# A change to a kernel

A Trainium2 kernel in raw Bass. Each change is traced through the code before it is run; then its result is given, and at the end why.

## The inputs

From the reference program:

~~~python
kernel_name = 'mk_gnn_preln_d4_gnn_r8_953ea3'
~~~

The reference program's inputs, by name, type and shape:

~~~text
x: float32 [12500, 16]
src: int32 [400000]
dst: int32 [400000]
edge_attr_8: float32 [400000, 8]
node_vec1: float32 [12500, 1]
L0_gnn_W1: float32 [16, 96]
L0_gnn_a_src1: float32 [3, 32]
L0_gnn_a_dst1: float32 [3, 32]
L0_gnn_b1: float32 [96]
L0_gnn_W2: float32 [96, 32]
L0_gnn_a_src2: float32 [1, 32]
L0_gnn_a_dst2: float32 [1, 32]
L0_gnn_b2: float32 [32]
L0_gnn_Wf: float32 [32, 16]
L0_gnn_bf: float32 [16]
L1_gnn_W1: float32 [64, 32]
L1_gnn_b1: float32 [64]
L1_gnn_W2: float32 [16, 64]
L1_gnn_b2: float32 [16]
L2_gnn_W_msg_tp: float32 [16, 8, 16]
L2_gnn_W_msg_lin: float32 [16, 16]
L2_gnn_W_upd_tp: float32 [16, 16, 16]
L2_gnn_W_upd_lin: float32 [16, 16]
L3_gnn_pre_w1: float32 [16, 256]
L3_gnn_pre_b1: float32 [256]
L3_gnn_pre_w2: float32 [256, 256]
L3_gnn_pre_b2: float32 [256]
L3_gnn_conv_w: float32 [256, 256]
L3_gnn_conv_b: float32 [256]
L3_gnn_post_w1: float32 [512, 256]
L3_gnn_post_b1: float32 [256]
L3_gnn_post_w2: float32 [256, 16]
L3_gnn_post_b2: float32 [16]
~~~

## The kernel

This version passes the check below. Parts that the changes do not touch are left out, as marked.

~~~python
from contextlib import ExitStack
import concourse.bass as bass
from concourse import mybir
# ... lines 4 to 9 stand in the diff
ds = bass.ds
P = 128
N = 12500
E = 400000
D = 16
EP = E // P
NT = -(-N // P)
NP = NT * P
CH = 125
NCH = EP // CH
SUB = 25
FULL = N // NT
REST = N - FULL * NT
BIG = 1e30
HID = 256
ACCS = 5
MT2 = 40
# ... lines 27 to 32 stand in the diff
    return ap.to_broadcast(shape)
class Chain:
    def __init__(self, eng, sem, base=0):
        self.eng, self.sem, self.base, self.n = eng, sem, base, 0
# ... lines 37 to 40 left out
def chunks(eng, count, peel, body, ring=2, tail=0):
    assert (count - peel - tail) % ring == 0
    for k in range(peel):
        body(k, k % ring)
    with eng.Fori(0, (count - peel - tail) // ring) as i:
        for j in range(ring):
            body(i * ring + (peel + j), (peel + j) % ring)
    for k in range(count - tail, count):
        body(k, k % ring)
def held(eng, *values):
    return [v if isinstance(v, int) else eng.snap(v) for v in values]
def first(k, n):
    return isinstance(k, int) and k < n
class Kernel:
# ... lines 55 to 58 left out
    def sb(self, name, shape, dt=F32, ctx=None):
        self.uid += 1
        return (ctx or self.ctx).enter_context(self.nc.sbuf_tensor(f"{name}_{self.uid}", shape, dt))
    def ps(self, name, shape, ctx):
        self.uid += 1
        return ctx.enter_context(self.nc.psum_tensor(f"{name}_{self.uid}", shape, F32))
    def sem(self, name, ctx):
        self.uid += 1
        s = ctx.enter_context(self.nc.semaphore(f"{name}_{self.uid}"))
        if s.num in self.sem_seen:
            self.sem_old.append(s)
        self.sem_seen.add(s.num)
        return s
# ... lines 72 to 80 left out
    def dram(self, name, shape, dt=F32):
        return self.nc.dram_tensor(name, shape, dt, kind="Internal").ap()
    def setup(self):
        nc, t = self.nc, self.t
        sb = self.sb
# ... lines 86 to 92 stand in the diff
        self.end_i = sb("end_i", [P, NT], I32)
        self.start_i = sb("start_i", [P, NT], I32)
# ... lines 95 to 101 left out
        self.tail = sb("last_rows", [P, HID])
        self.counts = sb("counts", [P, NT])
        self.order_w = sb("order_weights", [P, 3])
# ... lines 105 to 110 stand in the diff
        self.acc_pe = self.dram("acc_matmul", (NP, D))
        self.acc = [self.dram(f"acc{i}", (NP + P, D)) for i in range(ACCS)]
        with ExitStack() as c:
# ... lines 114 to 121 left out
            s_in, s_dve, s_pool, s_pe = (self.sem(x, c) for x in ("loaded", "dve_done", "pool_done", "pe_done"))
            s_z, s_x, s_samp, s_prep = (self.sem(x, c) for x in ("zeroed", "x_loaded", "samples_written", "prepared"))
# ... lines 124 to 129 stand in the diff
                def _(sp):
                    sp.dma_start(dsti[:], t["dst"].rearrange("(p c) -> p c", p=P)).then_inc(s_in, 16)
                    sp.dma_start(self.sidx[:], t["src"].rearrange("(p c) -> p c", p=P)).then_inc(s_in, 16)
                    sp.wait_ge(s_dve, 2)
# ... lines 134 to 152 left out
                def _(v):
                    v.memset(self.X[:], 0.0).then_inc(s_dve, 1)
                    v.memset(zer[:], 0.0).then_inc(s_dve, 1)
                    v.wait_ge(s_in, 32)
# ... lines 157 to 163 stand in the diff
                    v.wait_ge(s_pool, 5)
# ... lines 165 to 170 stand in the diff
                    pe.wait_ge(s_dve, 3)
                    pe.matmul(pq[:, 0:P], bcast(dstf[:, 0:1], [P, P]), self.ident[:], start=True, stop=True)
                    pe.matmul(pq[:, P:2 * P], bcast(dstf[:, EP - 1:EP], [P, P]), self.ident[:], start=True, stop=True).then_inc(s_pe, 1)
# ... lines 174 to 177 left out
            part = sb("part", [P, NT + 1], F32, c)
# ... lines 179 to 185 left out
            pos = sb("pos", [P, NT], F32, c)
# ... lines 187 to 192 stand in the diff
            wm, wb = sb("column_masks", [P, 3], F32, c), sb("powers", [P, 4], F32, c)
            wi = sb("power_bits", [P, 2], I32, c)
            with self.block() as block:
# ... lines 196 to 275 left out
                def _(pe):
# ... lines 277 to 294 stand in the diff
                    for s in range(3):
# ... lines 296 to 337 left out
    def linear(self, X, K, W, M, Y, bias=None, add=False):
        nc = self.nc
        C, GT = {16: (7, 14), 32: (2, 14), 48: (2, 2)}.get(K, (1, 7))
        groups, turns = NT // GT, GT // C
        KC, MC = C * K, C * M
# ... lines 343 to 417 left out
    def table(self, T, width, tab, starts=None, col=0, w=0):
# ... lines 419 to 435 left out
    def fixup(self, rows, W, tail, heads=0):
# ... lines 437 to 445 left out
            M = sb("maxima", [P, 1 + P])
            T = sb("scratch", [P, P])
            U = sb("scratch2", [P, P])
            neg = sb("neg", [P, P])
# ... lines 450 to 452 left out
            B = ps("back", [P, 4, P])
# ... lines 454 to 537 left out
    def node_rows(self, rows, R, Y):
        nc = self.nc
        with ExitStack() as c:
            s_g = self.dsem("node_rows")
            with self.block() as block:
                @block.gpsimd
                def _(g):
                    for i in range(NT):
# ... lines 546 to 566 stand in the diff
            PR = sb("products", [P, F, CH])
            OUT = [sb(f"scanned{b}", [P, CH, R]) for b in range(2)]
            D0 = sb("first_dst_rows", [P, WT])
            s_ix = [sem(f"index_in{b}") for b in range(2)]
            s_st = [sem(f"starts_in{b}") for b in range(2)]
            s_g = [self.dsem(f"gathered{b}") for b in range(2)]
            s_o = [sem(f"rows_out{b}") for b in range(2)]
            s_used, s_v, s_e, s_x, s_done, s_pass = (sem(x) for x in (
# ... lines 575 to 579 left out
            HG, HR, HC = 5, 4, 60
# ... lines 581 to 587 left out
            OL = [sb(f"low_onehot{b}", [P, HG, P], BF16) for b in range(HR)]
            OH = [sb(f"high_onehot{b}", [P, HG, NT], BF16) for b in range(HR)]
# ... lines 590 to 625 stand in the diff
                        w(v.tensor_copy(lowf, low))
                        w(v.tensor_scalar(low, idx, 7, None, ALU.logical_shift_right))
                        w(v.tensor_copy(highf, low))
                    def onehots(ob, a):
                        v.tensor_tensor(OL[ob][:], bcast(io[:].unsqueeze(1), [P, HG, P]),
                                        bcast(LOf[:, a:a + HG].unsqueeze(2), [P, HG, P]), ALU.is_equal)
                        v.tensor_tensor(OH[ob][:], bcast(io[:, 0:NT].unsqueeze(1), [P, HG, NT]),
                                        bcast(HIf[:, a:a + HG].unsqueeze(2), [P, HG, NT]), ALU.is_equal).then_inc(s_oh, 1)
                    if part == 0:
                        each = lambda t: t[:].rearrange("p (k c) -> p k c", c=HG)
                        src_bits(w0, self.sidx[:].rearrange("p (k c) -> p k c", c=CH)[:, :, 2 * HC:CH], each(LO), each(LOf), each(HIf))
                        for q in range(EARLY):
# ... lines 638 to 654 stand in the diff
                        w(v.tensor_copy(ST[0][:, 0, :], D0[:, ad_col:ad_col + heads]) if first(k, 1) else
                          v.tensor_copy(M[:, :, 0:1], last_m[:].unsqueeze(2)))
                        for h in range(heads):
# ... lines 658 to 664 stand in the diff
                        if first(k, 1):
                            v.tensor_copy(M[:, :, 0:1], last_m[:].unsqueeze(2))
                        for h in range(heads):
                            ins = v.tensor_tensor_scan(M[:, h, 1:1 + CH], ng, EE[:, h, :], last_m[:, h:h + 1], ALU.add, ALU.max)
                        w(ins)
                        w(v.tensor_tensor(XD[:], M[:, :, 0:CH], bcast(ng.unsqueeze(1), [P, heads, CH]), ALU.add))
# ... lines 671 to 680 stand in the diff
                            for f in range(F + 1):
# ... lines 682 to 720 stand in the diff
                    @block.vector
                    def _(v):
                        v.tensor_copy(self.counts[:], hp[:, 0:NT]).then_inc(s1, 1)
            else:
                cT = sb("counts_T", [P, P])
                hd = self.dram("src_degree", (NP,))
                s1, s2, s3, s4 = (sem(x) for x in ("counts_ready", "counts_turned", "counts_out", "counts_in"))
                with self.block() as block:
                    @block.vector
                    def _(v):
                        v.tensor_tensor(self.counts[:], self.counts[:], hp[:, 0:NT], ALU.add).then_inc(s1, 1)
                        v.wait_ge(s2, 1)
                        v.tensor_copy(cT[0:NT, :], hp[0:NT, P:2 * P]).then_inc(s1, 1)
# ... lines 734 to 738 left out
                    def _(sp):
                        sp.wait_ge(s1, 2)
                        sp.dma_start(hd.rearrange("(a b) -> a b", b=P), cT[0:NT, :]).then_inc(s3, 16)
                        sp.wait_ge(s3, 16)
# ... lines 743 to 748 stand in the diff
# ... lines 749 to 753 left out
            x = sb("exps", [P, 2, NT, heads])
# ... lines 755 to 800 left out
    def layer0(self):
        nc, t = self.nc, self.t
        F2 = 32
        with ExitStack() as c:
# ... lines 805 to 844 left out
            S1 = sb("S1", [P, NT, 3 * D])
            with ExitStack() as c2:
# ... lines 847 to 850 left out
                with self.block() as block:
                    @block.vector
                    def _(v):
                        v.tensor_copy(T1[:, :, 0:3], Y[:, :, 0:3])
# ... lines 855 to 861 stand in the diff
            S2 = S1[:].rearrange("p t f -> p (t f)")[:, 0:NT * F2].rearrange("p (t f) -> p t f", f=F2)
            with ExitStack() as c2:
                T2 = self.sb("T2", [P, NT, F2 + 2], F32, c2)
                with ExitStack() as c3:
                    Y1 = self.sb("Y1", [P, NT, 96], F32, c3)
                    self.linear(S1, 3 * D, W1b[:], 96, Y1, bias=b1[:])
# ... lines 868 to 874 stand in the diff
                @block.vector
                def _(v):
                    v.tensor_tensor(S2, S2, bcast(b2[:].unsqueeze(1), [P, NT, F2]), ALU.add).then_inc(s_b, 1)
# ... lines 878 to 885 left out
        sb, sem = (lambda n, s, d=F32: self.sb(n, s, d, c)), (lambda n: self.sem(n, c))
# ... lines 887 to 893 left out
        o.s_eq, o.s_sum, o.s_sv, o.s_ixs, o.s_chunk, o.s_pass, o.s_sp = (sem(x) for x in (
            "equality_ready", "sums_ready", "sums_copied", "sum_rows_ready", "chunk_added", "pool_passed", "rows_passed"))
# ... lines 896 to 901 left out
        at, used = held(sp, k * CH + j * o.width * ACCS, k * o.sums + self.row_groups(o, j - 2))
# ... lines 903 to 905 left out
        src = self.src_rows.rearrange("(o c) p -> o c p", o=1)[:, ds(at, n * ACCS), :]
# ... lines 907 to 916 left out
        j, at = g // o.width, g % o.width * ACCS
# ... lines 918 to 924 left out
    def tile_buffers(self, c, o, mt, onehot, lanes=2):
        sb, sem = (lambda n, s, d=F32: self.sb(n, s, d, c)), (lambda n: self.sem(n, c))
        o.mt, o.OW, o.ring, o.lanes = mt, onehot, len(onehot), lanes
        o.LOI = sb("src_bits", [P, mt], I32)
        o.LO = [sb(f"src_row{b}", [P, mt]) for b in range(2)]
        o.H8 = sb("src_lane", [P, mt])
# ... lines 931 to 941 left out
    def src_bits(self, v, w, o, src, b):
        w(v.tensor_copy(o.LOI[:], src))
        w(v.tensor_scalar(o.LOI[:], o.LOI[:], 7, None, ALU.bitwise_and))
        w(v.tensor_copy(o.H8[:], o.LOI[:]))
        w(v.tensor_copy(o.LOI[:], src))
        w(v.tensor_scalar(o.LOI[:], o.LOI[:], 3, None, ALU.logical_shift_right))
        w(v.tensor_copy(o.LO[b][:], o.LOI[:]))
    def lanes(self, v, w, o):
        w(v.tensor_tensor(o.E8[:], bcast(self.iota_f[:, 0:8].unsqueeze(1), [P, o.mt, 8]),
                          bcast(o.H8[:].unsqueeze(2), [P, o.mt, 8]), ALU.is_equal))
# ... lines 952 to 981 left out
        for part in range(PARTS):
# ... lines 983 to 1038 left out
    def sum_accumulators(self, A, parts, clear, rows=None, Y=None):
# ... lines 1040 to 1154 left out
    def sheaf_edges(self, rows, W1z, W2b, b1, b2):
# ... lines 1156 to 1159 left out
        with ExitStack() as c:
# ... lines 1161 to 1169 left out
            Q = sb("products", [P, CH, 2 * D])
# ... lines 1171 to 1213 left out
            with self.block() as block:
                @block.sync
                def _(sp):
                    def load(k, b):
                        at, before, last = held(sp, k * CH, k - 1, k * 1)
                        if not first(k, 2):
                            sp.wait_ge(s_used, before)
                        sp.dma_start(IX[b][:], srcv[:, ds(at, CH)]).then_inc(s_ix[b], 16)
                        if not first(k, 1):
                            sp.wait_ge(s_stu, last)
                        sp.dma_start(ST[:], stv[:, ds(at, CH), :]).then_inc(s_st, 16)
                    def step(k, b):
                        for j in range(o.loads):
                            if j == 2 and not (isinstance(k, int) and k == NCH - 1):
                                load(k + 1, 1 - b)
                            self.rows_in(sp, o, k, b, j)
# ... lines 1230 to 1352 left out
                def _(v):
# ... lines 1354 to 1361 left out
                    def compute(k, b):
# ... lines 1363 to 1373 left out
                        for f in range(D):
                            ins = v.tensor_tensor_scan(XY[:, 0:CH, D + f], sm, ST[:, :, 1 + f], DL[1 - b][:, f:f + 1], ALU.mult, ALU.add)
# ... lines 1376 to 1382 stand in the diff
                        self.src_bits(v, w, o, srcc[:, SC:CH], b)
                        w(v.tensor_scalar(o.LN[b][:], o.LO[b][:], -1.0, None, ALU.mult))
                        v.sem_inc(o.s_lo, 1)
# ... lines 1386 to 1459 left out
    def layer2(self):
# ... lines 1461 to 1463 left out
        with ExitStack() as c:
# ... lines 1465 to 1491 left out
            with ExitStack() as c2:
                A = self.sb("src_sums", [P, NT, D], F32, c2)
                B = self.sb("messages", [P, NT, D], F32, c2)
                OP = self.sb("outer", [P, NT, P], F32, c2)
# ... lines 1496 to 1521 left out
    def message_edges(self, Wm, NE_):
        nc = self.nc
        W = D + 1
        norm = (D * NE_) ** -0.5
        with ExitStack() as c:
# ... lines 1527 to 1532 stand in the diff
            D0 = sb("first_dst_rows", [P, W])
# ... lines 1534 to 1548 left out
            s_used, s_v, s_pm, s_t, s_pt, s_m, s_ms = (sem(x) for x in (
                "inputs_used", "dve_chain", "outer_ready", "transposed", "transposed_copied", "message_ready", "message_copied"))
            s_d0 = self.dsem("first_dst_in")
            GR, GS = -(-CH // 4), o.sums
# ... lines 1553 to 1558 stand in the diff
                def _(sp):
                    def load(k, b, used):
                        at, before = held(sp, k * CH, used)
                        if not first(k, 2):
                            sp.wait_ge(s_used, before)
# ... lines 1564 to 1569 stand in the diff
                                load(k + 1, 1 - b, k * 1)
                            self.rows_in(sp, o, k, b, j)
# ... lines 1572 to 1607 left out
                    def products(k, b):
                        for s in range(GR + 1):
                            if s < GR:
                                transposes(k, b, s)
                            if s >= 1:
                                second(k, b, s - 1)
                            for g in range(GS):
                                if need[g] + 2 == s:
                                    sums(k, g)
                            if s >= 1 and not first(k, 1):
                                for i in tiles[s - 1]:
                                    self.tile_sum(pe, o, k - 1, 1 - b, i)
# ... lines 1620 to 1640 left out
                    def step(k, b):
                        for s in range(GR + 1):
                            if s < GR:
                                n = min(4, CH - 4 * s)
                                r = (b + s) % 2
                                a.wait_ge(s_t, k * GR + (s + 1))
                                if not first(k, 1) or s >= 2:
                                    a.wait_ge(s_m, k * GR + (s - 1))
                                nc.scalar.activation(PT[r][:, 0:n * P], tp[r][:, 0:n * P], ACT.Copy).then_inc(s_pt, 1)
                            if s >= 1:
                                silu(k, s - 1)
                            for g in range(GS):
                                if need[g] + 2 == s:
                                    sums_out(k, b, g)
                            if s < GR and not first(k, 1):
                                if s == 0:
                                    a.wait_ge(o.s_lo, k * 1)
                                for i in tiles[s]:
                                    self.onehot_act(a, o, k - 1, 1 - b, i)
# ... lines 1660 to 1664 left out
                def _(v):
# ... lines 1666 to 1668 left out
                    K = [0]
# ... lines 1670 to 1683 stand in the diff
                        for f in range(D):
                            ins = v.tensor_tensor_scan(XF[b][:, :, f], sm, ST[b][:, :, 1 + f], XF[1 - b][:, CH - 1, f:f + 1], ALU.mult, ALU.add)
# ... lines 1686 to 1781 left out
            s_sp = sem("sp_passed")
# ... lines 1783 to 1883 left out
        RING = 4
        count = EP // SUB
# ... lines 1886 to 1902 left out
                    def load(k, b):
                        at, stored, done = held(sp, k * SUB, turn(k, b, 32) - 32, k - (RING - 2))
                        if not first(k, RING):
                            sp.wait_ge(s_o[b], stored)
                            sp.sem_inc(s_sp, 1)
                            sp.wait_ge(s_done, done)
                            sp.sem_inc(s_sp, 1)
                        sp.dma_start(IX[b][:], srcv[:, ds(at, SUB)]).then_inc(s_ix[b], 16)
# ... lines 1911 to 1966 left out
            s_sp = sem("sp_passed")
# ... lines 1968 to 1974 left out
                    def load(g, i):
                        at, used = held(sp, g * 1, g - 1)
                        if not first(g, 2):
                            sp.wait_ge(s_1, used)
                            sp.sem_inc(s_sp, 1)
                        sp.dma_start(HD[i][:].rearrange("p m n -> p (m n)").unsqueeze(1), hidv[:, ds(at, 1), :]).then_inc(s_hd[i], 16)
# ... lines 1981 to 2087 left out
~~~

## The check

Each version is built for the chip and then run in the instruction-level simulator with its race detector on. The run must end, and the outputs must be finite and agree with the reference within bounds. A version can fail by a data race, a semaphore race, a deadlock, NaN or inf, wrong values, a read of memory that it has not written, or a refusal by the build. The simulator fills memory that was never written with NaN and refuses most reads of bytes that still belong to an earlier tile. The race detector takes semaphore waits and drains, with what follows from them, as order. Queue order serves between TensorE's matmuls and transposes, except in the row-tile case below; on another engine it does not order a compute instruction's write after an earlier compute instruction's read, whatever the distance. It also counts as data races, when nothing orders them, two engines on one PSUM bank and 32-partition quadrant, reads included; two matmuls from different row tiles of one tiling mode into one bank and quadrant; and two Pool instructions in which different Q7 cores both read or both write the same 16 partitions, the cores being counted from each operand's start partition. A wait on an engine's compute instruction covers its earlier compute instructions. Most reads of SBUF or PSUM bytes last written under another tensor's name are refused, padding included.

## Change 1, to the kernel above

~~~diff
--- before.py
+++ after.py
@@ -4,6 +4,7 @@
 F32 = mybir.dt.float32
 I32 = mybir.dt.int32
 BF16 = mybir.dt.bfloat16
+F16 = mybir.dt.float16
 ALU = mybir.AluOpType
 ACT = mybir.ActivationFunctionType
 AX = mybir.AxisListType
@@ -27,6 +28,8 @@
 MT = 55
 PARTS = 3
 Q8 = NP // 8
+CODES = -(-Q8 // P)
+BLK = 4
 EQC = CH - MT2
 assert EP * P == E and NCH * CH == EP and EQC % ACCS == 0 and MT >= MT2 and (CH - MT) % ACCS == 0
 def bcast(ap, shape):
@@ -86,7 +89,6 @@
         self.ident = sb("ident", [P, P])
         self.lower = sb("lower", [P, P])
         self.same = sb("same", [P, EP])
-        self.srcf = sb("srcf", [P, EP])
         self.sidx = sb("sidx", [P, EP], I32)
         self.X = sb("X", [P, NT, D])
         self.H = sb("H", [P, NT, D])
@@ -105,6 +107,7 @@
         self.order_t = sb("order_tests", [P, 3])
         self.iota_f = sb("iota_f", [P, P])
         self.src_rows = self.dram("src_rows", (EP, P))
+        self.code_rows = self.dram("src_code_rows", (EP, 2 * P), F16)
         self.starts3 = self.dram("starts3", (E + NP, 3))
         self.starts1 = self.dram("starts1", (E + NP, 1))
         self.starts17 = self.dram("starts17", (E + NP, D + 1))
@@ -124,6 +127,8 @@
             pq = self.ps("bc", [P, 512], c)
             NB = EP // SUB
             samp = sb("samp", [P, NB], F32, c)
+            bits = sb("src_bits", [P, EP], I32, c)
+            srcf, codef, lanef = (sb(n, [P, EP], F32, c) for n in ("srcf", "src_code", "src_lane"))
             samples = self.dram("samples", (P, NB))
             with self.block() as block:
                 @block.sync
@@ -157,7 +162,7 @@
                     v.tensor_copy(dstf[:], dsti[:]).then_inc(s_dve, 1)
                     v.wait_ge(s_dve, 3)
                     v.tensor_copy(samp[:], dstf[:, 0:EP:SUB]).then_inc(s_dve, 1)
-                    v.tensor_copy(self.srcf[:], self.sidx[:])
+                    v.tensor_copy(srcf[:], self.sidx[:])
                     v.tensor_copy(self.dst0_i[:], dsti[:, 0:1])
                     v.memset(self.same[:, 0:1], 0.0)
                     v.tensor_tensor(self.same[:, 1:EP], dstf[:, 1:EP], dstf[:, 0:EP - 1], ALU.is_equal)
@@ -165,6 +170,13 @@
                     v.tensor_copy(self.iota_f[:], ifi[:])
                     v.tensor_copy(io[:], ioi[:])
                     v.tensor_copy(pf[:], pi[:]).then_inc(s_dve, 1)
+                    v.tensor_scalar(bits[:], self.sidx[:], 3, None, ALU.logical_shift_right).then_inc(s_dve, 1)
+                    v.wait_ge(s_dve, 6)
+                    v.tensor_copy(codef[:], bits[:]).then_inc(s_dve, 1)
+                    v.wait_ge(s_dve, 7)
+                    v.tensor_scalar(bits[:], self.sidx[:], 7, None, ALU.bitwise_and).then_inc(s_dve, 1)
+                    v.wait_ge(s_dve, 8)
+                    v.tensor_copy(lanef[:], bits[:]).then_inc(s_dve, 1)
                 @block.tensor
                 def _(pe):
                     pe.wait_ge(s_pool, 7)
@@ -187,6 +199,7 @@
             s_v, s_i, s_g2u = (self.sem(x, c) for x in ("dve_chain", "indices", "samples_used"))
             s_g2, s_g3 = self.dsem("samples_in"), self.dsem("edges_in")
             turned = [sb(f"src_turned{i}", [P, P], F32, c) for i in range(2)]
+            turned16 = [sb(f"src_code_turned{i}", [P, 2, P], F16, c) for i in range(2)]
             tps = [self.ps(f"src_turned_ps{i}", [P, 512], c) for i in range(2)]
             s_tp, s_tc = self.sem("src_turned", c), self.sem("src_turned_copied", c)
             s_to = [self.sem(f"src_rows_out{i}", c) for i in range(2)]
@@ -277,18 +290,24 @@
                     for k in range(NCH):
                         if k >= 2:
                             pe.wait_ge(s_tc, k - 1)
-                        pe.transpose(tps[k % 2][0:CH, 0:P], self.srcf[:, k * CH:(k + 1) * CH], self.ident[:]).then_inc(s_tp, 1)
+                        for i, values in enumerate((srcf, codef, lanef)):
+                            last = pe.transpose(tps[k % 2][0:CH, i * P:(i + 1) * P], values[:, k * CH:(k + 1) * CH], self.ident[:])
+                        last.then_inc(s_tp, 1)
                 @block.scalar
                 def _(a):
                     for k in range(NCH):
                         a.wait_ge(s_tp, k + 1)
                         if k >= 2:
-                            a.wait_ge(s_to[k % 2], 16 * (k // 2))
-                        nc.scalar.activation(turned[k % 2][0:CH, :], tps[k % 2][0:CH, 0:P], ACT.Copy).then_inc(s_tc, 1)
+                            a.wait_ge(s_to[k % 2], 32 * (k // 2))
+                        nc.scalar.activation(turned[k % 2][0:CH, :], tps[k % 2][0:CH, 0:P], ACT.Copy)
+                        nc.scalar.activation(turned16[k % 2][0:CH, :, :], tps[k % 2][0:CH, P:3 * P].rearrange("p (a b) -> p a b", b=P),
+                                             ACT.Copy).then_inc(s_tc, 1)
                         a.wait_ge(s_tc, k + 1)
                         a.dma_start(self.src_rows[k * CH:(k + 1) * CH, :], turned[k % 2][0:CH, :]).then_inc(s_to[k % 2], 16)
+                        a.dma_start(self.code_rows[k * CH:(k + 1) * CH, :],
+                                    turned16[k % 2][0:CH, :, :].rearrange("p a b -> p (a b)")).then_inc(s_to[k % 2], 16)
                     for i in range(2):
-                        a.wait_ge(s_to[i], 16 * ((NCH + 1 - i) // 2))
+                        a.wait_ge(s_to[i], 32 * ((NCH + 1 - i) // 2))
                 @block.gpsimd
                 def _(g):
                     g.wait_ge(s_i, 1)
@@ -546,21 +565,35 @@
                         g.indirect_dma_start(Y[:, i, :], None, rows, bass.IndirectOffsetOnAxis(
                             ap=self.end_i[:, i:i + 1], axis=0)).then_inc(s_g, 16)
                     g.wait_ge(s_g, 16 * NT)
-    def gat_edges(self, tab, WT, heads, F, starts, rows, ad_col, part):
+    def gat_edges(self, tab, WT, heads, F, starts, rows, ad_col, part, spare, load_alpha):
         nc = self.nc
         W = heads * (F + 1)
         R = W + heads
+        HF = heads + F
+        PX = (36, 20)[part]
+        PC = CH - PX
+        NB = PX // BLK
+        HALVES = 8 * F // P
+        LPH = 8 // HALVES
+        RING = (3, 5)[part]
+        assert NB * BLK == PX and (2 * NB) % RING == 0
         with ExitStack() as c:
             sb, sem = (lambda n, s, d=F32: self.sb(n, s, d, c)), (lambda n: self.sem(n, c))
-            by_head = lambda t, n: t[:, 0:heads * n].rearrange("p (h c) -> p h c", h=heads)
-            neg = sb("neg", [P, EP])
+            by_head = lambda t, n: t.rearrange("p (h c) -> p h c", h=heads)
+            neg = [sb(f"neg{b}", [P, CH]) for b in range(2)]
             IX = [sb(f"src_index{b}", [P, CH], I32) for b in range(2)]
             G = [sb(f"gathered{b}", [P, CH, WT]) for b in range(2)]
             ST = [sb(f"start_values{b}", [P, CH, heads]) for b in range(2)]
-            AD = by_head(self.ps("alpha_dst", [P, 512], c), CH)
+            if heads > 1:
+                banks = [self.ps(n, [P, 512], c) for n in ("alpha_dst", "maxima", "weights")]
+                at = [0, 0, 0]
+            else:
+                banks = [self.ps("alpha_dst_maxima_weights", [P, 512], c)] * 3
+                at = [0, CH, 2 * CH + 1]
+            AD = by_head(banks[0][:, at[0]:at[0] + heads * CH], CH)
             EE = sb("scores", [P, heads, CH])
-            M = by_head(self.ps("maxima", [P, 512], c), 1 + CH)
-            XP = by_head(self.ps("weights", [P, 512], c), CH)
+            M = by_head(banks[1][:, at[1]:at[1] + heads * (1 + CH)], 1 + CH)
+            XP = by_head(banks[2][:, at[2]:at[2] + heads * CH], CH)
             XD = sb("decays", [P, heads, CH])
             last_ad = sb("last_alpha_dst", [P, heads])
             last_m = sb("last_maxima", [P, heads])
@@ -590,36 +623,93 @@
             hp = self.ps("histogram", [P, 512], c)
             s_io, s_oh, s_ohu = (sem(x) for x in ("iota", "onehots_ready", "onehots_used"))
             assert NT * P >= N and NT <= P and GROUPS % HR == 0 and 2 * HC + HG == CH
+            TB = sb("table_parts", [P, PARTS, CODES, 8 * F], BF16)
+            spare_at = CODES * BLK * P // 2
+            CO = [spare[:, 0:spare_at].bitcast(BF16).rearrange("p (t e) -> p t e", e=BLK * P),
+                  sb("code_onehot1", [P, CODES, BLK * P], BF16)[:]]
+            MK = [spare[:, spare_at:spare_at + BLK * P]] + [sb(f"masked{i}", [P, BLK * P])[:] for i in range(1, 2 * HALVES)]
+            TF = sb("table_f32", [P, CODES, 8 * F])[:] if part else OUT[0][:].rearrange("p c r -> p (c r)")[:, 0:CODES * 8 * F].rearrange("p (t x) -> p t x", t=CODES)
+            CR = [sb(f"code_rows{i}", [P, BLK, 2, P], F16) for i in range(RING)]
+            cid, cidi = sb("code_of", [P, CODES]), sb("code_of_int", [P, CODES], I32)
+            hid, hidi = sb("lane_of", [P, HALVES]), sb("lane_of_int", [P, 1], I32)
+            WS = sb("select_weights", [F, HF])
+            SEL = sb("select", [P, HF])
+            gp = [self.ps(f"lanes_ps{i}", [P, 512], c) for i in range(2 * HALVES)]
+            gq = self.ps("picked_ps", [P, 512], c)
+            (s_tz, s_tf, s_tb, s_al, s_se, s_sel, s_og, s_gp, s_mk, s_gq, s_gc, s_sp) = (sem(x) for x in (
+                "table_cleared", "table_in", "table_split", "alpha_in", "select_weights_ready", "select_ready",
+                "codes_ready", "lanes_ready", "masked_ready", "picked_ready", "picked_copied", "sp_passed"))
+            s_cr = [sem(f"code_rows_in{i}") for i in range(RING)]
+            crow = self.code_rows.rearrange("(o c) x -> o c x", o=1)
             with self.block() as block:
                 @block.sync
                 def _(sp):
+                    sp.wait_ge(s_tz, 1)
+                    feat = tab[:, heads:HF]
+                    for t_ in range(CODES):
+                        m = min(P, Q8 - t_ * P)
+                        sp.dma_start(TF[0:m, t_, :].rearrange("p (h f) -> p h f", f=F),
+                                     feat[t_ * 8 * P:(t_ * P + m) * 8, :].rearrange("(p h) f -> p h f", h=8)).then_inc(s_tf, 16)
+                    load_alpha(sp, WS, s_al)
                     def load(k, b):
                         at, used = held(sp, k * CH, k - 1)
                         if not first(k, 2):
                             sp.wait_ge(s_used, used)
+                            sp.sem_inc(s_sp, 1)
                         sp.dma_start(IX[b][:], srcv[:, ds(at, CH)]).then_inc(s_ix[b], 16)
                         sp.dma_start(ST[b][:], stv[:, ds(at, CH), :]).then_inc(s_st[b], 16)
-                    chunks(sp, NCH, 3, load)
+                    def codes(k, b, q):
+                        i = ((1 - b) * NB + q) % RING
+                        at, picked = held(sp, k * CH + PC + q * BLK, (k - 1) * NB + (q - RING + 1))
+                        if not first(k, 2) or q >= RING:
+                            sp.wait_ge(s_mk, picked)
+                            sp.sem_inc(s_sp, 1)
+                        sp.dma_start(CR[i][:].rearrange("p c a e -> p c (a e)"),
+                                     bcast(crow[:, ds(at, BLK), :], [P, BLK, 2 * P])).then_inc(s_cr[i], 16)
+                    def step(k, b):
+                        if not (isinstance(k, int) and k == NCH - 1):
+                            load(k + 1, 1 - b)
+                            for q in range(NB):
+                                codes(k + 1, 1 - b, q)
+                    load(0, 0)
+                    chunks(sp, NCH, 2, step, tail=1)
                 @block.gpsimd
                 def _(g):
                     g.iota(ioi[:], pattern=[[1, P]], base=0, channel_multiplier=0).then_inc(s_io, 1)
+                    g.iota(cidi[:], pattern=[[P, CODES]], base=0, channel_multiplier=1).then_inc(s_io, 1)
+                    g.iota(hidi[:], pattern=[[0, 1]], base=0, channel_multiplier=1).then_inc(s_io, 1)
                     g.indirect_dma_start(D0[:], None, tab, bass.IndirectOffsetOnAxis(ap=self.dst0_i[:], axis=0)).then_inc(s_d0, 16)
                     def gather(k, b):
                         g.wait_ge(s_ix[b], (k - b) * 8 + 16)
                         g.sem_inc(s_pass, 1)
-                        for j in range(CH):
+                        for j in range(CH if first(k, 1) else PC):
                             g.indirect_dma_start(G[b][:, j, :], None, tab, bass.IndirectOffsetOnAxis(
                                 ap=IX[b][:, j:j + 1], axis=0)).then_inc(s_g[b], 16)
                     chunks(g, NCH, 3, gather)
                 @block.vector
                 def _(v):
                     w0 = Chain(v, s_v)
-                    v.tensor_scalar(neg[:], self.same[:], 1.0, BIG, ALU.subtract, ALU.mult)
+                    v.memset(TF[:, CODES - 1, :], 0.0).then_inc(s_tz, 1)
                     v.memset(last_ad[:], 0.0)
                     v.memset(last_m[:], -BIG)
                     w0(v.memset(OUT[1][:], 0.0))
-                    v.wait_ge(s_io, 1)
+                    v.wait_ge(s_io, 3)
                     w0(v.tensor_copy(io[:], ioi[:]))
+                    w0(v.tensor_copy(cid[:], cidi[:]))
+                    w0(v.tensor_scalar(hidi[:], hidi[:], F.bit_length() - 1, None, ALU.logical_shift_right))
+                    w0(v.tensor_copy(hid[:, 0:1], hidi[:]))
+                    if HALVES > 1:
+                        w0(v.tensor_scalar(hid[:, 1:2], hid[:, 0:1], float(LPH), None, ALU.add))
+                    v.wait_ge(s_al, 16)
+                    v.tensor_copy(WS[:, heads:HF], self.ident[0:F, 0:F]).then_inc(s_se, 1)
+                    v.wait_ge(s_sel, 1)
+                    w0(v.tensor_copy(SEL[:], gq[:, 0:HF]))
+                    v.wait_ge(s_tf, 16 * CODES)
+                    for i in range(PARTS):
+                        w0(v.tensor_copy(TB[:, i], TF))
+                        if i < PARTS - 1:
+                            w0(v.tensor_tensor(TF, TF, TB[:, i], ALU.subtract))
+                    v.sem_inc(s_tb, 1)
                     K = [0]
                     def src_bits(w, idx, low, lowf, highf):
                         w(v.tensor_scalar(low, idx, P - 1, None, ALU.bitwise_and))
@@ -638,17 +728,37 @@
                             if q >= HR:
                                 v.wait_ge(s_ohu, q - HR + 1)
                             onehots(q % HR, q * HG)
-                    def count_src(k, w):
-                        src_bits(w, self.sidx[:, ds(k * CH + part * HC, HC)], LO[:, 0:HC], LOf[:, 0:HC], HIf[:, 0:HC])
-                        for q in range(GROUPS):
+                    def lanes(k, b, s):
+                        if isinstance(k, int) and k == NCH - 1:
+                            return
+                        if s >= 2:
+                            n, q = b * NB + s - 2, s - 2
+                            v.wait_ge(s_gp, k * NB + (q + 1))
+                            lane = CR[n % RING][:, :, 1, :]
+                            for h in range(HALVES):
+                                ins = v.scalar_tensor_tensor(MK[(n % 2) * HALVES + h].rearrange("p (c e) -> p c e", e=P), lane, hid[:, h:h + 1],
+                                                             gp[(n % 2) * HALVES + h][:].rearrange("p (c e) -> p c e", e=P), ALU.is_equal, ALU.mult)
+                            ins.then_inc(s_mk, 1)
+                        if s < NB:
+                            n = b * NB + s
+                            v.wait_ge(s_cr[n % RING], self.ring_loads(k, b, s, NB, RING))
+                            if s < 2 and not first(k, 1):
+                                v.wait_ge(s_gp, k * NB + (s - 1))
+                            code = CR[n % RING][:, :, 0, :]
+                            for t_ in range(CODES):
+                                ins = v.tensor_scalar(CO[n % 2][:, t_, :].rearrange("p (c e) -> p c e", e=P), code, cid[:, t_:t_ + 1], None, ALU.is_equal)
+                            ins.then_inc(s_og, 1)
+                    def count_src(k, q0, q1):
+                        for q in range(q0, q1):
                             if not first(k, 1) or q >= HR or EARLY:
                                 v.wait_ge(s_ohu, k * GROUPS + (EARLY + q - HR + 1))
                             onehots((EARLY + q) % HR, q * HG)
                     def compute(k, b):
                         w = Chain(v, s_v, w0.n + k * K[0] if not first(k, 1) else w0.n)
-                        sm, ng = self.same[:, ds(k * CH, CH)], neg[:, ds(k * CH, CH)]
+                        sm, ng = self.same[:, ds(k * CH, CH)], neg[b][:]
                         m = k * 8 + 16 - 8 * b if not isinstance(k, int) else 16 * (k // 2 + 1)
-                        count_src(k, w)
+                        w(v.tensor_scalar(ng, sm, 1.0, BIG, ALU.subtract, ALU.mult))
+                        src_bits(w, self.sidx[:, ds(k * CH + part * HC, HC)], LO[:, 0:HC], LOf[:, 0:HC], HIf[:, 0:HC])
                         v.wait_ge(s_st[b], m)
                         if first(k, 1):
                             v.wait_ge(s_d0, 16)
@@ -658,7 +768,11 @@
                             ins = v.tensor_tensor_scan(AD[:, h, :], sm, ST[b][:, :, h], last_ad[:, h:h + 1], ALU.mult, ALU.add)
                         w(ins)
                         w(v.tensor_copy(last_ad[:].unsqueeze(2), AD[:, :, CH - 1:CH]))
-                        v.wait_ge(s_g[b], m * CH)
+                        lanes(k, b, 0)
+                        lanes(k, b, 1)
+                        v.wait_ge(s_g[b], m * PC + (16 * PX if b == 0 else 0))
+                        if not first(k, 1):
+                            v.wait_ge(s_gc, k * NB)
                         w(v.tensor_tensor(EE[:], AD, G[b][:, :, 0:heads].rearrange("p c h -> p h c"), ALU.add))
                         w(v.tensor_scalar(XP, EE[:], 0.2, None, ALU.mult))
                         w(v.tensor_tensor(EE[:], EE[:], XP, ALU.max))
@@ -671,10 +785,13 @@
                         v.tensor_tensor(XD[:], XD[:], M[:, :, 1:1 + CH], ALU.subtract)
                         v.tensor_tensor(XP, EE[:], M[:, :, 1:1 + CH], ALU.subtract).then_inc(s_e, 1)
                         v.tensor_copy(last_m[:].unsqueeze(2), M[:, :, CH:CH + 1])
+                        lanes(k, b, 2)
                         if not first(k, 2):
                             v.wait_ge(s_o[b], m - 16)
                         w(v.tensor_copy(OUT[b][:, :, W:R], M[:, :, 1:1 + CH].rearrange("p h c -> p c h")))
                         v.wait_ge(s_x, k + 1)
+                        parts = heads if heads > 1 else 2
+                        cut = (F + 1) // parts if heads == 1 else (F + 1) // 2
                         for h in range(heads):
                             w(v.tensor_tensor(PR[:], G[b][:, :, heads:heads + F].rearrange("p c f -> p f c"),
                                               bcast(XP[:, h, :].unsqueeze(1), [P, F, CH]), ALU.mult))
@@ -682,39 +799,97 @@
                                 col = h * (F + 1) + f
                                 ins = v.tensor_tensor_scan(OUT[b][:, :, col], XD[:, h, :], XP[:, h, :] if f == 0 else PR[:, f - 1, :],
                                                            OUT[1 - b][:, CH - 1, col:col + 1], ALU.mult, ALU.add)
+                                if f == cut:
+                                    lanes(k, b, 3 + 2 * h)
                             if h < heads - 1:
                                 w(ins)
+                                lanes(k, b, 4 + 2 * h)
                         ins.then_inc(s_done, 1)
                         v.sem_inc(s_used, 1)
                         v.wait_ge(s_done, k + 1)
+                        seen = 2 + 2 * heads
+                        lanes(k, b, seen)
+                        left = NB + 1 - seen
+                        for i in range(left + 1):
+                            count_src(k, GROUPS * i // (left + 1), GROUPS * (i + 1) // (left + 1))
+                            if i < left:
+                                lanes(k, b, seen + 1 + i)
                         if first(k, 1):
                             K[0] = w.n
                         assert w.n == K[0]
-                    chunks(v, NCH, 3, compute)
+                    chunks(v, NCH, 2, compute, tail=1)
                     v.tensor_copy(self.tail[:, 0:R], OUT[(NCH - 1) % 2][:, CH - 1, :])
                 @block.scalar
                 def _(a):
+                    def copies(k, b, q0, q1):
+                        for q in range(q0, q1):
+                            a.wait_ge(s_gq, k * NB + (q + 1))
+                            if q == 0 and not first(k, 1):
+                                a.wait_ge(s_used, k * 1)
+                            nc.scalar.activation(G[1 - b][:, PC + q * BLK:PC + (q + 1) * BLK, 0:HF],
+                                                 gq[:, 0:BLK * HF].rearrange("p (c f) -> p c f", f=HF), ACT.Copy).then_inc(s_gc, 1)
                     def exps(k, b):
                         at = k * CH if isinstance(k, int) else a.snap(k * CH)
+                        more = not (isinstance(k, int) and k == NCH - 1)
                         a.wait_ge(s_e, k + 1)
                         nc.scalar.activation(XD[:], XD[:], ACT.Exp)
                         nc.scalar.activation(XP, XP, ACT.Exp).then_inc(s_x, 1)
+                        early = 2 * heads - 1
+                        if more:
+                            copies(k, b, 0, early)
                         a.wait_ge(s_done, k + 1)
                         a.dma_start(outv[:, ds(at, CH), :], OUT[b][:]).then_inc(s_o[b], 16)
-                    chunks(a, NCH, 3, exps)
+                        if more:
+                            copies(k, b, early, NB)
+                    chunks(a, NCH, 2, exps, tail=1)
                     for b in range(2):
                         a.wait_ge(s_o[b], 16 * ((NCH + 1 - b) // 2))
                 @block.tensor
                 def _(pe):
+                    pe.wait_ge(s_se, 1)
+                    pe.matmul(gq[:, 0:HF], bcast(self.ident[0:F, 0:F].unsqueeze(1), [F, P // F, F]).rearrange("p a f -> p a f"), WS[:], start=True, stop=True).then_inc(s_sel, 1)
                     def count(n, ob, opening):
                         pe.wait_ge(s_oh, n + 1)
                         for j in range(HG):
                             last = pe.matmul(hp[:, 0:NT], OL[ob][:, j, :], OH[ob][:, j, :],
                                              start=opening and j == 0, stop=False, skip_group_check=True)
                         last.then_inc(s_ohu, 1)
+                    def pick(k, b, s):
+                        if isinstance(k, int) and k == NCH - 1:
+                            return
+                        if s >= 2:
+                            n, q = b * NB + s - 2, s - 2
+                            pe.wait_ge(s_mk, k * NB + (q + 1))
+                            if not first(k, 1) or q >= 1:
+                                pe.wait_ge(s_gc, k * NB + q)
+                            for j in range(BLK):
+                                for h in range(HALVES):
+                                    last = pe.matmul(gq[:, j * HF:(j + 1) * HF], MK[(n % 2) * HALVES + h][:, j * P:(j + 1) * P], SEL[:],
+                                                     start=h == 0, stop=h == HALVES - 1)
+                            last.then_inc(s_gq, 1)
+                        if s < NB:
+                            n = b * NB + s
+                            pe.wait_ge(s_og, k * NB + (s + 1))
+                            for h in range(HALVES):
+                                for t_ in range(CODES):
+                                    for i in range(PARTS):
+                                        last = pe.matmul(gp[(n % 2) * HALVES + h][:], TB[:, i, t_, h * P:(h + 1) * P], CO[n % 2][:, t_, :],
+                                                         start=t_ == 0 and i == 0, stop=t_ == CODES - 1 and i == PARTS - 1)
+                            last.then_inc(s_gp, 1)
                     for q in range(EARLY):
                         count(q, q % HR, q == 0)
-                    chunks(pe, NCH * GROUPS, HR, lambda n, ob: count(n + EARLY, (ob + EARLY) % HR, EARLY == 0 and first(n, 1)), HR)
+                    pe.wait_ge(s_tb, 1)
+                    def products(k, b):
+                        seen = 2 + 2 * heads
+                        for s in range(seen + 1):
+                            pick(k, b, s)
+                        left = NB + 1 - seen
+                        for i in range(left + 1):
+                            for q in range(GROUPS * i // (left + 1), GROUPS * (i + 1) // (left + 1)):
+                                count(k * GROUPS + (q + EARLY), (EARLY + q) % HR, EARLY == 0 and first(k, 1) and q == 0)
+                            if i < left:
+                                pick(k, b, seen + 1 + i)
+                    chunks(pe, NCH, 2, products, tail=1)
             if part == 0:
                 s1 = sem("counts_kept")
                 with self.block() as block:
@@ -743,6 +918,11 @@
                         sp.dma_start(self.deg_s[:], hd.rearrange("(p t) -> p t", p=P)).then_inc(s4, 16)
                         sp.wait_ge(s4, 16)
         self.fixup(rows, W, self.tail, heads)
+    def ring_loads(self, k, b, q, per, ring):
+        if isinstance(k, int):
+            return 16 * ((k * per + q) // ring + 1)
+        turns = 8 * (2 * per // ring)
+        return k * turns + (16 * ((b * per + q) // ring + 1) - b * turns)
     def gat_nodes(self, TN, heads, F, ad_col, rows, S):
         nc = self.nc
         W = heads * (F + 1)
@@ -855,7 +1035,9 @@
                         v.tensor_copy(T1[:, :, 3:3 + D], self.H[:])
                         v.tensor_copy(T1[:, :, 3 + D:6 + D], Y[:, :, 3:6]).then_inc(s_c, 1)
                 self.table(T1, 6 + D, tab1, self.starts3, 3 + D, 3)
-                self.gat_edges(tab1, 6 + D, 3, D, self.starts3, rows1, 3 + D, 0)
+                def load_alpha1(sp, WS, s_al):
+                    sp.dma_start(WS[:, 0:3], W1x[:, 0:3]).then_inc(s_al, 16)
+                self.gat_edges(tab1, 6 + D, 3, D, self.starts3, rows1, 3 + D, 0, S1[:].rearrange("p t f -> p (t f)"), load_alpha1)
                 self.gat_nodes(T1, 3, D, 3 + D, rows1, S1)
             rows2 = self.dram("gat2_rows", (E + 1, F2 + 2))
             tab2 = self.dram("gat2_table", (NP, F2 + 2))
@@ -868,7 +1050,10 @@
                     self.selu(Y1[:], 96)
                     self.linear(Y1, 96, W2x[:], F2 + 2, T2)
                 self.table(T2, F2 + 2, tab2, self.starts1, F2 + 1, 1)
-                self.gat_edges(tab2, F2 + 2, 1, F2, self.starts1, rows2, F2 + 1, 1)
+                def load_alpha2(sp, WS, s_al):
+                    with nc.allow_non_contiguous_dma(reason="a small vector, a value per partition"):
+                        sp.dma_start(WS[:, 0:1], t["L0_gnn_a_src2"].rearrange("h c -> c h")).then_inc(s_al, 16)
+                self.gat_edges(tab2, F2 + 2, 1, F2, self.starts1, rows2, F2 + 1, 1, S1[:].rearrange("p t f -> p (t f)"), load_alpha2)
                 self.gat_nodes(T2, 1, F2, F2 + 1, rows2, S2)
             s_b = self.sem("biased", c)
             with self.block() as block:
@@ -1376,7 +1561,7 @@
                         w(ins)
                         v.tensor_copy(DL[b][:], XY[:, CH - 1, D:2 * D]).then_inc(s_stu, 1)
                         v.wait_ge(s_g[b], m * CH)
-                        v.tensor_copy(srcc[:], self.srcf[:, ds(k * CH, CH)])
+                        v.tensor_copy(srcc[:], IX[b][:])
                         v.tensor_copy(XY[:, 0:CH, 0:D], G[b][:, :, 1:W]).then_inc(s_xy, 1)
                         w(v.tensor_copy(SN[:], G[b][:, :, 0]))
                         v.sem_inc(s_used, 1)
@@ -1527,6 +1712,7 @@
             sb, sem = (lambda n, s, d=F32: self.sb(n, s, d, c)), (lambda n: self.sem(n, c))
             ST = [sb(f"start_values{b}", [P, CH, W]) for b in range(2)]
             EA = [sb(f"edge_attr{b}", [P, CH, NE_]) for b in range(2)]
+            IX = [sb(f"src_index{b}", [P, CH], I32) for b in range(2)]
             XF = [sb(f"dst_features{b}", [P, CH, D]) for b in range(2)]
             PM = [sb(f"outer{b}", [P, 4, D, NE_]) for b in range(2)]
             PT = [sb(f"outerT{b}", [P, 512]) for b in range(2)]
@@ -1553,6 +1739,7 @@
             need = [(ACCS * g + ACCS - 1) // 4 for g in range(GS)]
             tiles = [range(q * MT2 // GR, (q + 1) * MT2 // GR) for q in range(GR)]
             stv = self.starts17[0:E, :].rearrange("(p c) w -> p c w", p=P)
+            srcv = self.t["src"].rearrange("(p c) -> p c", p=P)
             eav = self.t["edge_attr_8"].rearrange("(p c) w -> p c w", p=P)
             with self.block() as block:
                 @block.sync
@@ -1564,6 +1751,7 @@
                             sp.sem_inc(o.s_sp, 1)
                         sp.dma_start(ST[b][:], stv[:, ds(at, CH), :]).then_inc(s_in[b], 16)
                         sp.dma_start(EA[b][:], eav[:, ds(at, CH), :]).then_inc(s_in[b], 16)
+                        sp.dma_start(IX[b][:], srcv[:, ds(at, CH)]).then_inc(s_in[b], 16)
                     def step(k, b):
                         for j in range(o.loads):
                             if j == 2 and not (isinstance(k, int) and k == NCH - 1):
@@ -1670,14 +1858,14 @@
                     def compute(k, b):
                         w = Chain(v, s_v, w0.n + k * K[0] if not first(k, 1) else w0.n)
                         sm = self.same[:, ds(k * CH, CH)]
-                        m = k * 16 + 32 - 16 * b if not isinstance(k, int) else 32 * (k // 2 + 1)
+                        m = k * 24 + 48 - 24 * b if not isinstance(k, int) else 48 * (k // 2 + 1)
                         v.wait_ge(s_in[b], m)
                         if first(k, 1):
                             v.wait_ge(s_d0, 16)
                             w(v.tensor_copy(ST[b][:, 0, :], D0[:]))
-                            v.tensor_copy(srcc[:], self.srcf[:, ds(k * CH, CH)])
+                            v.tensor_copy(srcc[:], IX[b][:])
                         else:
-                            w(v.tensor_copy(srcc[:], self.srcf[:, ds(k * CH, CH)]))
+                            w(v.tensor_copy(srcc[:], IX[b][:]))
                         if not first(k, 2):
                             v.wait_ge(o.s_chunk, k - 1)
                         v.tensor_copy(o.IXS[b][:], self.sidx[:, ds(k * CH, CH)]).then_inc(o.s_ixs, 1)
~~~

### Trace

1. The hunks in order.
- Constants: F16, CODES = 13 (Q8 = 12544/8 = 1568) and BLK = 4.
- Persistent srcf is removed (12500 B), and DRAM code_rows in fp16 is added.
- Setup: bits, srcf, codef and lanef; DVE steps raise s_dve to 9; turned16; three transposes per chunk into tps; s_to counts 32 per turn.
- gat_edges: new parameters; neg becomes two [P, CH] tiles; AD, M and XP share one PSUM bank when heads == 1. New TB, CO, MK, TF, CR, SEL, gp and gq with semaphores s_tz to s_sp and s_cr. The last PX columns of G now come from PE and ScalarE instead of gathers.
- ring_loads helper; two load_alpha callbacks; S1 passed as spare.
- sheaf_edges and message_edges take src from IX; s_in counts 48 per turn in message_edges.

2. Setup. The earlier increments end with pf at s_dve = 5. The added lines give 6 (shift), 7 (codef), 8 (and) and 9 (lanef). Each dependent op waits for the value before it, and the second write of bits follows `v.wait_ge(s_dve, 7)`, so the read by codef is finished. sidx is loaded before `s_in` reaches 32. The largest code is 12499 >> 3 = 1562, below 2048, so fp16 holds it exactly.

3. Turning. Three [CH, 128] transposes take 384 of 512 fp32 columns in one bank. Two ScalarE reads follow `s_tp`, and PE reuses the bank after `s_tc`, which sits on the second activation and covers the first. The two DMAs follow `a.wait_ge(s_tc, k + 1)`. Reuse of turned at k = 2 waits for 32 on s_to[0], which is both DMAs of k = 0. This closes.

4. PSUM count in gat_edges. Part 0 (heads 3, F 16): HALVES = 1, so 3 banks + hp + 2 gp + gq = 7. Part 1 (heads 1, F 32): HALVES = 2, so 1 + hp + 4 gp + gq = 7. Both fit 8 banks. In part 1 the columns are AD 0..124, M 125..250 and XP 251..375, inside 512.

5. SBUF. spare is S1 with 98·48 = 4704 fp32; CO[0] takes 13·512/2 = 3328 and MK[0] another 512, ending at 3840. In part 0 TF takes 1664 of the 6750 fp32 in OUT[0]. Part 1 adds TB 19968 B, CO[1] 13312, three MK 6144, CR 10240 and TF 13312, against 25000 B freed in srcf and neg. The whole total cannot be formed, because many allocations are in lines left out.

6. Table load. The last code tile gets 1568 − 12·128 = 32 rows; `v.memset(TF[:, CODES - 1, :], 0.0)` with s_tz comes before the DMAs, so the remaining partitions are zero. The three bf16 parts are made after s_tf reaches 16·13, each step chained by w0. PE reads TB only after s_tb. WS: the DMA fills alpha, DVE waits for s_al and writes the identity, and PE waits for s_se. This closes.

7. Ring protocol, part 0, NB = 9. `lanes` runs s = 0, 1, 2, then 3 to 7 inside the heads, then 8, 9, 10; `pick` follows the same order. At s = 2 DVE waits for s_gp = 1, posted by pick(0), which waits only for s_og = 1. PE at s = 2 waits for mask 1, which DVE posts at once. MK slot n % 2 is rewritten after s_gp q + 1, and pick(q) follows the matmul into gq for q − 2 in queue order. CO and gp reuse are held by the same waits. CR: load q waits for s_mk (k − 1)·9 + q − 2 with RING = 3; at k = 1 in the loop numbering, that is the mask three blocks back. ScalarE copies 5 blocks before s_done, and DVE has posted 6 masks by s = 7. No cycle appears. Part 1 has NB = 5 and one early copy, with masks 0 and 1 before s_done; it also closes.

8. G. The first chunk gathers 125 columns and later ones 89 (part 0). For b = 0 the wait is m·89 + 16·36; at k = 2, m = 32 gives 16·(89 + 125), which agrees. For b = 1 it is 16·89 per turn. The copied columns wait for `s_gc` at k·NB, and the copy into G[1 − b] waits for s_used k, so the older reads are over. gq is read by ScalarE after s_gq, and PE rewrites it after s_gc.

9. Shared bank, part 1. Question: is every ScalarE access to XP ordered against DVE accesses to AD and M, which now lie in the same bank? DVE issues
`v.tensor_tensor(XP, EE[:], M[:, :, 1:1 + CH], ALU.subtract).then_inc(s_e, 1)`
then `v.tensor_copy(last_m[:].unsqueeze(2), M[:, :, CH:CH + 1])`, and later
`w(v.tensor_copy(OUT[b][:, :, W:R], M[:, :, 1:1 + CH]...))`. Only after that comes `v.wait_ge(s_x, k + 1)`.
ScalarE does `a.wait_ge(s_e, k + 1)`, then exp of XD in SBUF, then `nc.scalar.activation(XP, XP, ACT.Exp)`, which reads and writes the bank.

10. At k = 0, s_e = 1 releases ScalarE. The copy of last_m reads M at column 250, all 128 partitions, and the OUT copy reads M 126..250. Nothing makes ScalarE wait for these two reads, and nothing makes DVE wait for s_x before them. The lanes(k, b, 2) call between them waits for s_gp and s_og work only, not for ScalarE's exponential. So both DVE reads are unordered with the ScalarE access of the same bank and quadrants. The Trainium skill (PSUM) says different columns of one bank still collide and that ScalarE against VectorE pairs count, reads included. In part 0 `banks` holds three tensors, so M and XP are apart and the pattern is harmless there. For heads == 1, `banks = [...] * 3` removes that separation.

11. sheaf and message edges. IX there is loaded with the other inputs: message_edges has three DMAs per turn, 48, and m for k = 2 is 24·2 + 48 = 96, which agrees. In sheaf the copy from IX precedes `v.sem_inc(s_used, 1)`. Where s_used is raised in message_edges is left out.

12. Weighing. Setup, the rings and the gather counts close. The part 1 bank sharing leaves two DVE reads of M unordered with ScalarE's exponential of XP in every chunk, on any schedule. Space is the only earlier risk, and it cannot be added up. The forecast is a data race by PSUM bank conflict in the second attention layer.

Verdict before the run: it fails with a data race (chance of passing: 4 in 100).

### Result

The version was refused by the build.

~~~text
AssertionError: matmul: the stationary operand (lhsT) lowers to [[128, 16], [0, 8], [1, 16]], which must be a [K, M] pattern with exactly one free dimension (got 3 dims including the partition dim); slice or rearrange lhsT so its free dims merge (the compiler back end: "RHS AP can only have one free dimension")
  line 2255, in four_layers: layer()
  line 1040, in layer0: self.gat_edges(tab1, 6 + D, 3, D, self.starts3, rows1, 3 + D, 0, S1[:].rearrange("p t f -> p (t f)"), load_alpha1)
  line 847, in gat_edges: @block.tensor
  line 850, in _: pe.matmul(gq[:, 0:HF], bcast(self.ident[0:F, 0:F].unsqueeze(1), [F, P // F, F]).rearrange("p a f -> p a f"), WS[:], start=True, stop=True).then_inc(s_sel, 1)
~~~

## Trying a fix

The build refuses the first matmul into `gq` because its stationary operand has two free dimensions. The pattern [[128, 16], [0, 8], [1, 16]] is 16 identity rows with 8 repeats (P // F) of 16 columns. Step 0 cannot merge with step 1, and the trailing rearrange merges nothing. F = 32 has the same slip. The change added this line. One repair is to lay the repeats out as 128 adjacent columns. DVE can write them into `MK[1]` before `s_se`. That tile is idle until DVE has passed `s_sel`, so it costs no space.

The patch also mends the race of step 10: `s_e` is raised before DVE reads M twice in the bank holding XP. Raising it after the `OUT` copy, whose chain wait covers both reads, orders them before ScalarE.

~~~diff
--- before.py
+++ after.py
@@ -702,4 +702,6 @@
                         w0(v.tensor_scalar(hid[:, 1:2], hid[:, 0:1], float(LPH), None, ALU.add))
                     v.wait_ge(s_al, 16)
+                    v.tensor_copy(MK[1][0:F, 0:P].rearrange("p (a f) -> p a f", f=F),
+                                  bcast(self.ident[0:F, 0:F].unsqueeze(1), [F, P // F, F]))
                     v.tensor_copy(WS[:, heads:HF], self.ident[0:F, 0:F]).then_inc(s_se, 1)
                     v.wait_ge(s_sel, 1)
@@ -784,5 +786,5 @@
                         w(v.tensor_tensor(XD[:], M[:, :, 0:CH], bcast(ng.unsqueeze(1), [P, heads, CH]), ALU.add))
                         v.tensor_tensor(XD[:], XD[:], M[:, :, 1:1 + CH], ALU.subtract)
-                        v.tensor_tensor(XP, EE[:], M[:, :, 1:1 + CH], ALU.subtract).then_inc(s_e, 1)
+                        v.tensor_tensor(XP, EE[:], M[:, :, 1:1 + CH], ALU.subtract)
                         v.tensor_copy(last_m[:].unsqueeze(2), M[:, :, CH:CH + 1])
                         lanes(k, b, 2)
@@ -790,4 +792,5 @@
                             v.wait_ge(s_o[b], m - 16)
                         w(v.tensor_copy(OUT[b][:, :, W:R], M[:, :, 1:1 + CH].rearrange("p h c -> p c h")))
+                        v.sem_inc(s_e, 1)
                         v.wait_ge(s_x, k + 1)
                         parts = heads if heads > 1 else 2
@@ -848,5 +851,5 @@
                 def _(pe):
                     pe.wait_ge(s_se, 1)
-                    pe.matmul(gq[:, 0:HF], bcast(self.ident[0:F, 0:F].unsqueeze(1), [F, P // F, F]).rearrange("p a f -> p a f"), WS[:], start=True, stop=True).then_inc(s_sel, 1)
+                    pe.matmul(gq[:, 0:HF], MK[1][0:F, 0:P], WS[:], start=True, stop=True).then_inc(s_sel, 1)
                     def count(n, ob, opening):
                         pe.wait_ge(s_oh, n + 1)
~~~

The stationary operand now has one free dimension of 128 columns for both values of F, and `s_se` covers both copies. The later signal makes ScalarE wait for both reads of M. DVE's waits before it, on `s_gp` and on `s_o[b]` of two chunks back, need no current exponential, so no cycle is added. No tile is added. What remains is risk in left-out lines and the unproved space total, since the build stopped early. Chance of passing: 66 in 100.

The patched version was refused by the build.

~~~text
AssertionError: ran out of SBUF while allocating tensor masked1_320 (dt.float32[128, 512]); need 2048B, have 1120B (base=228224, top=229344)
  line 1059, in layer0: self.gat_edges(tab2, F2 + 2, 1, F2, self.starts1, rows2, F2 + 1, 1, S1[:].rearrange("p t f -> p (t f)"), load_alpha2)
  line 630, in gat_edges: MK = [spare[:, spare_at:spare_at + BLK * P]] + [sb(f"masked{i}", [P, BLK * P])[:] for i in range(1, 2 * HALVES)]
  line 581, in <lambda>: sb, sem = (lambda n, s, d=F32: self.sb(n, s, d, c)), (lambda n: self.sem(n, c))
  line 64, in sb: return (ctx or self.ctx).enter_context(self.nc.sbuf_tensor(f"{name}_{self.uid}", shape, dt))
~~~

### A second try, on top of the first

The first try cured the refused matmul. The build now reaches part 1, and SBUF space, which step 5 could not total, runs out. Before `masked1` 1120 B are free. The three masks need 6144 B, `TF` 13312, `CR` 10240, and `cid` to `SEL` about 512. `counts_T` adds 512, so 30720 B are needed and about 29600 are missing.

`TF` is used only before the chunks, and its 3328 fp32 fit the 125·34 = 4250 of `OUT[0]`, as in part 0. One `CO` tile for part 1 frees 13312 B, provided the write of block s waits for the matmuls of block s − 1. `RING` 2 divides 2·NB = 10 and saves 6144. These save 32768 B and keep masks and arithmetic. Shrinking `TB` instead would cost precision.

~~~diff
--- before.py
+++ after.py
@@ -576,5 +576,5 @@
         HALVES = 8 * F // P
         LPH = 8 // HALVES
-        RING = (3, 5)[part]
+        RING = (3, 2)[part]
         assert NB * BLK == PX and (2 * NB) % RING == 0
         with ExitStack() as c:
@@ -626,8 +626,8 @@
             TB = sb("table_parts", [P, PARTS, CODES, 8 * F], BF16)
             spare_at = CODES * BLK * P // 2
-            CO = [spare[:, 0:spare_at].bitcast(BF16).rearrange("p (t e) -> p t e", e=BLK * P),
-                  sb("code_onehot1", [P, CODES, BLK * P], BF16)[:]]
+            CO = [spare[:, 0:spare_at].bitcast(BF16).rearrange("p (t e) -> p t e", e=BLK * P)]
+            CO.append(CO[0] if part else sb("code_onehot1", [P, CODES, BLK * P], BF16)[:])
             MK = [spare[:, spare_at:spare_at + BLK * P]] + [sb(f"masked{i}", [P, BLK * P])[:] for i in range(1, 2 * HALVES)]
-            TF = sb("table_f32", [P, CODES, 8 * F])[:] if part else OUT[0][:].rearrange("p c r -> p (c r)")[:, 0:CODES * 8 * F].rearrange("p (t x) -> p t x", t=CODES)
+            TF = OUT[0][:].rearrange("p c r -> p (c r)")[:, 0:CODES * 8 * F].rearrange("p (t x) -> p t x", t=CODES)
             CR = [sb(f"code_rows{i}", [P, BLK, 2, P], F16) for i in range(RING)]
             cid, cidi = sb("code_of", [P, CODES]), sb("code_of_int", [P, CODES], I32)
@@ -745,5 +745,8 @@
                             n = b * NB + s
                             v.wait_ge(s_cr[n % RING], self.ring_loads(k, b, s, NB, RING))
-                            if s < 2 and not first(k, 1):
+                            if part:
+                                if s >= 1 or not first(k, 1):
+                                    v.wait_ge(s_gp, k * NB + s)
+                            elif s < 2 and not first(k, 1):
                                 v.wait_ge(s_gp, k * NB + (s - 1))
                             code = CR[n % RING][:, :, 0, :]
~~~

Part 1 then has 14432 B for 11264 B of tiles, which leaves about 3 KB. The new wait needs only pick(s − 1). Before `s_done` that reaches pick(2), which needs mask 0 and copies of the chunk before, so no cycle forms. With two code slots each load waits for the mask two blocks back, and DVE posts it before it waits for that load. Left-out allocations and faults hidden in the first full run remain the risk. Chance of passing: 70 in 100.

The patched version passed the check.

The run confirms the second patch: part 1 fits and every check passes. The first run had shown the refusal gone. The patch cures the faults, though it was not run on a chip. The later `s_e` was not tested alone, and part 0, whose banks were apart, now also starts its exponentials later. Part 1 gives up its second `CO` tile and three `CR` slots. "each load waits" is too wide: `if not first(k, 2) or q >= RING` exempts two. The first try's list of DVE's waits before `s_e` leaves out `s_cr`: `lanes(k, b, 2)` waits for a code load too, which needs earlier masks and no current exponential. That the chain waits after the `OUT` copy rests on lines of `Chain` that are left out; the clean run agrees with it.

## Why change 1 failed

The rule that decides the case is the message's own: lhsT must have exactly one free dimension. The kernel before the change built no such operand; the broadcast `bcast(dstf[:, 0:1], [P, P])` repeats one column and has a single free dimension.

The second fault is plain capacity: every tile of part 1 must fit beside those still open, and `masked1`, the next one after the second code tile, did not. The PSUM race never reached the detector; before the change M and XP had banks of their own.

On a chip. The build refuses this version, so no program exists and nothing reaches a chip.

The trace in hindsight. Step 6 went wrong. It follows `WS` to "PE waits for s_se" and closes there, having checked only the order of the writes. The `pe.matmul(gq[:, 0:HF], bcast(...)...)` that consumes them was never opened, and its lhsT was taken as legal.

Steps 9 and 10 name a PSUM race in part 1 that follows from the printed lines, but no run showed it: the first build stopped in part 0, the second on space, and the patched version signals `s_e` after both M reads. One detail of step 10 is wrong: `lanes(k, b, 2)` waits on `s_gp` and `s_cr`, while `s_og` is raised by DVE itself. The race does not depend on it. Step 12 ranked this race above any refusal, naming space as the only earlier risk. Space did stop the second build.

Step 5 set 62976 B of listed part 1 buffers against 25000 B freed and left the matter open. Two `neg` tiles take 1000 B of that back, so the net freed is 24000 B. The excess of 38976 B was a strong warning, and `TF` already had a home in `OUT[0]` in part 0.

To carry over. When a change adds a matmul whose stationary operand is a broadcast view, write out its [step, count] pairs after lowering and check that the free dimensions merge into one. A step-0 repeat in front of a step-1 run does not merge, and a rearrange with identical sides changes nothing.
